# Hand-synchronised Bass kernel for a graph-attention layer and an int8-style FFN over 16 four-graph tiles: full first version

A Trainium2 kernel in raw Bass, reviewed for correctness before it was run.

## The reference

~~~python
import numpy as np
import jax
import jax.numpy as jnp
def _softmax(x, axis=-1):
    return jax.nn.softmax(x, axis=axis)
def _gelu(x):
    return jax.nn.gelu(x, approximate=True)
def _silu(x):
    return jax.nn.silu(x)
def _sigmoid(x):
    return jax.nn.sigmoid(x)
def _layernorm(x, axis=-1, eps=1e-05):
    m = jnp.mean(x, axis=axis, keepdims=True)
    v = jnp.var(x, axis=axis, keepdims=True)
    return (x - m) / jnp.sqrt(v + eps)
def _scatter_add(tgt, idx, src, axis=0):
    return tgt.at[idx].add(src)
def _segment_sum(src, seg, n):
    return jax.ops.segment_sum(src, seg, n)
kernel_name = 'mk_adj_ffn_d1_adj_r2_c7a965'
def setup_inputs(seed: int=0):
    np.random.seed(seed)
    _w = jnp.asarray
    def _rec_inputs():
        import jax
        import jax.numpy as jnp
        _gk = jax.random.key(seed)
        x = 7.22e-05 + 1 * jax.random.normal(jax.random.fold_in(_gk, 1), (64, 128, 512), jnp.float32)
        _w = (1.0 + jnp.arange(128, dtype=jnp.float32)) ** (-0.5)
        _w = _w / _w.mean()
        _pij = jnp.clip(0.125 * _w[:, None] * _w[None, :], 0.0, 1.0)
        _a = jax.random.uniform(jax.random.fold_in(_gk, 2), (128, 128)) < _pij
        _a = jnp.logical_or(_a, jnp.eye(128, dtype=bool))
        _af = _a.astype(jnp.float32)
        adj = _af
        return (x, adj)
    x, adj = _rec_inputs()
    def _L0_gnn_setup():
        import jax, jax.numpy as jnp
        import numpy as np
        EPS = 1e-08
        def _row_stochastic_causal(A, causal_mask):
            A = A * causal_mask
            deg = jnp.maximum(A.sum(axis=-1, keepdims=True), EPS)
            return A / deg
        key = jax.random.key(seed)
        k = jax.random.split(key, 5)
        B, N, D = (4, 1024, 512)
        s = 1.0 / np.sqrt(D)
        h = jax.random.normal(k[0], (B, N, D), dtype=jnp.float32)
        W_lang = jax.random.normal(k[1], (D, D), dtype=jnp.float32) * s
        W_grav = jax.random.normal(k[2], (D, D), dtype=jnp.float32) * s
        W_V = jax.random.normal(k[3], (D, D), dtype=jnp.float32) * s
        W_O = jax.random.normal(k[4], (D, D), dtype=jnp.float32) * s
        causal_mask = jnp.tril(jnp.ones((N, N), dtype=jnp.float32))
        gate_logit = jnp.zeros((), jnp.float32)
        log_sigma = jnp.zeros((), jnp.float32)
        return {'h': h, 'causal_mask': causal_mask, 'W_lang': W_lang, 'W_grav': W_grav, 'W_V': W_V, 'W_O': W_O, 'gate_logit': gate_logit, 'log_sigma': log_sigma}
    _L0_gnn_all = _L0_gnn_setup()
    _L0_gnn_in = {k: v for k, v in _L0_gnn_all.items() if k in ('W_lang', 'W_grav', 'W_V', 'W_O', 'gate_logit', 'log_sigma')}
    del _L0_gnn_all
    def _L0_ffn_setup():
        import jax, jax.numpy as jnp
        import numpy as np
        INT8_MAX = 127.0
        def _absmax_scale(x, axes):
            amax = jnp.max(jnp.abs(x), axis=axes, keepdims=True)
            return jnp.maximum(amax, 1e-12) / INT8_MAX
        key = jax.random.key(seed)
        k1, k2 = jax.random.split(key)
        lhs = jax.random.normal(k1, (4, 4096, 512), dtype=jnp.float32)
        rhs = jax.random.normal(k2, (512, 512), dtype=jnp.float32)
        return {'lhs': lhs, 'rhs': rhs}
    _L0_ffn_all = _L0_ffn_setup()
    _L0_ffn_in = {k: v for k, v in _L0_ffn_all.items() if k in ('rhs',)}
    del _L0_ffn_all
    return {'x': x, 'adj': adj, 'L0_gnn_W_lang': _L0_gnn_in['W_lang'], 'L0_gnn_W_grav': _L0_gnn_in['W_grav'], 'L0_gnn_W_V': _L0_gnn_in['W_V'], 'L0_gnn_W_O': _L0_gnn_in['W_O'], 'L0_gnn_gate_logit': _L0_gnn_in['gate_logit'], 'L0_gnn_log_sigma': _L0_gnn_in['log_sigma'], 'L0_ffn_rhs': _L0_ffn_in['rhs']}
def reference(x, adj, L0_gnn_W_lang, L0_gnn_W_grav, L0_gnn_W_V, L0_gnn_W_O, L0_gnn_gate_logit, L0_gnn_log_sigma, L0_ffn_rhs):
    import jax
    import jax.numpy as jnp
    def _L0_gnn_ref(h, causal_mask, W_lang, W_grav, W_V, W_O, gate_logit, log_sigma):
        import jax, jax.numpy as jnp
        import numpy as np
        EPS = 1e-08
        def _row_stochastic_causal(A, causal_mask):
            A = A * causal_mask
            deg = jnp.maximum(A.sum(axis=-1, keepdims=True), EPS)
            return A / deg
        z_l = jnp.einsum('bnd,ed->bne', h, W_lang)
        z_g = jnp.einsum('bnd,ed->bne', h, W_grav)
        v = jnp.einsum('bnd,ed->bne', h, W_V)
        N = h.shape[-2]
        not_eye = 1.0 - jnp.eye(N, dtype=h.dtype)
        zn = z_l / jnp.maximum(jnp.linalg.norm(z_l, axis=-1, keepdims=True), EPS)
        A_l = jnp.maximum(jnp.einsum('bnd,bmd->bnm', zn, zn), 0.0) * not_eye
        sq = jnp.sum(z_g * z_g, axis=-1, keepdims=True)
        d2 = jnp.maximum(sq + jnp.swapaxes(sq, -1, -2) - 2.0 * jnp.einsum('bnd,bmd->bnm', z_g, z_g), 0.0)
        sigma = jnp.exp(log_sigma)
        A_g = jnp.exp(-d2 / (2.0 * sigma * sigma)) * not_eye
        K_l = _row_stochastic_causal(A_l, causal_mask)
        K_g = _row_stochastic_causal(A_g, causal_mask)
        w_l = jax.nn.sigmoid(gate_logit)
        K = w_l * K_l + (1.0 - w_l) * K_g
        out = jnp.einsum('bnm,bmd->bnd', K, v)
        return jnp.einsum('bnd,ed->bne', out, W_O)
    def _L0_ffn_ref(lhs, rhs):
        import jax, jax.numpy as jnp
        import numpy as np
        INT8_MAX = 127.0
        def _absmax_scale(x, axes):
            amax = jnp.max(jnp.abs(x), axis=axes, keepdims=True)
            return jnp.maximum(amax, 1e-12) / INT8_MAX
        lhs_scale = _absmax_scale(lhs, (2,))
        rhs_scale = _absmax_scale(rhs, (0,))
        q_lhs = jnp.clip(jnp.round(lhs / lhs_scale), -INT8_MAX, INT8_MAX).astype(jnp.int8)
        q_rhs = jnp.clip(jnp.round(rhs / rhs_scale), -INT8_MAX, INT8_MAX).astype(jnp.int8)
        acc = jax.lax.dot_general(q_lhs, q_rhs, (((2,), (0,)), ((), ())), preferred_element_type=jnp.int32)
        return acc.astype(jnp.float32) * lhs_scale * rhs_scale
    x = x + _L0_gnn_ref(_layernorm(x, axis=-1), adj, L0_gnn_W_lang, L0_gnn_W_grav, L0_gnn_W_V, L0_gnn_W_O, L0_gnn_gate_logit, L0_gnn_log_sigma)
    x = x + _L0_ffn_ref(_layernorm(x, axis=-1), L0_ffn_rhs)
    return x
_drawn_inputs = setup_inputs
def setup_inputs(seed=0):
    import zlib
    import numpy as np
    out = dict(_drawn_inputs(seed))
    spreads = {}
    factors = {}
    for name, (base, spread) in spreads.items():
        noise = np.random.default_rng([zlib.crc32(name.encode()), seed]).standard_normal(out[name].shape)
        drawn = base * np.exp(spread * noise) if base else spread * noise
        out[name] = jnp.asarray(drawn.astype(out[name].dtype))
    for name, factor in factors.items():
        out[name] = (out[name] * factor).astype(out[name].dtype)
    return out
~~~

## The kernel

A first version; none has passed the check yet.

The kernel fuses layernorm, the two-branch graph mixing (cosine and Gaussian adjacency), the residual, a second layernorm and the quantised matmul. It pipelines these over 16 tiles of four graphs. W_V and W_O are folded into one matrix, and fp32 precision is kept by splitting operands into float32r high and low parts. PSUM is a six-bank ring plus two Gram banks, with the waits for bank reuse derived from a slot table. x tiles are prefetched into a three-slot ring, and all ordering is by explicit semaphores.

~~~python
from contextlib import ExitStack
import concourse.bass as bass
from concourse import mybir
ALU = mybir.AluOpType
ACT = mybir.ActivationFunctionType
AX_X = mybir.AxisListType.X
F32 = mybir.dt.float32
F32R = mybir.dt.float32r
BF16 = mybir.dt.bfloat16
RMAX = bass.bass_isa.ReduceOp.absmax
P = 128
G = 4
LN_EPS = 1e-5
EPS = 1e-8
INT8_MAX = 127.0
QSCALE_MIN = 1e-12
MAGIC = 1.5 * 2.0 ** 23
XRING = 3
SLOTS = ([("zl", 0, "cur"), ("zl", 1, "cur"), ("inv", 0, "prev"), ("zl", 2, "cur"), ("zl", 3, "cur"),
          ("zg", 0, "cur"), ("kT", 0, "prev"), ("zg", 1, "cur")]
         + [("kv", g, "prev") for g in range(G)]
         + [("zg", 2, "cur"), ("zg", 3, "cur"), ("v", 0, "cur"), ("v", 1, "cur"), ("v", 2, "cur"),
            ("qT", 0, "prev"), ("v", 3, "cur"), ("qT", 1, "prev")]
         + [("hT", k, "next") for k in range(4)]
         + [("ffn", g, "prev") for g in range(G)])
RING = 6
BANK = {(name, k): n % RING for n, (name, k, _) in enumerate(SLOTS)}
PRO_SLOTS = [(w, k) for w in ("wl", "wg", "wo", "wvo", "hT0") for k in range(4)]
PRO_BANK = {s: n % RING for n, s in enumerate(PRO_SLOTS)}
def adj_gnn_ffn_kernel(nc, x, adj, w_lang, w_grav, w_v, w_o, gate_logit, log_sigma, ffn_rhs, out):
    B, N, D = x.shape
    assert N == P and D == 4 * P and B % G == 0
    C = D // P
    T = B // G
    x_rows = x.rearrange("(t g) n d -> n t g d", g=G)
    out_rows = out.rearrange("(t g) n d -> n t g d", g=G)
    def stages_of(i):
        if not isinstance(i, int):
            return {"prev", "cur", "next"}
        s = set()
        if i > 0:
            s.add("prev")
        if i < T:
            s.add("cur")
        if i < T - 1:
            s.add("next")
        return s
    with ExitStack() as ctx:
        def sb(name, shape, dt=F32):
            return ctx.enter_context(nc.sbuf_tensor(name, shape, dt))
        def sem(name):
            return ctx.enter_context(nc.semaphore(name))
        ident = sb("ident", [P, P])
        ident_bf = sb("ident_bf", [P, P], BF16)
        zeros = sb("zeros", [P, P])
        wl_hi, wl_lo = sb("wl_hi", [P, C, D], F32R), sb("wl_lo", [P, C, D], F32R)
        wg_hi, wg_lo = sb("wg_hi", [P, C, D], F32R), sb("wg_lo", [P, C, D], F32R)
        wvo_hi, wvo_lo = sb("wvo_hi", [P, C, D], F32R), sb("wvo_lo", [P, C, D], F32R)
        q_rhs = sb("q_rhs", [P, C, D], BF16)
        rhs_scale = sb("rhs_scale", [P, D])
        edge_mask = sb("edge_mask", [P, N])
        adj_sb = sb("adj_sb", [P, N])
        off_diag = sb("off_diag", [P, N])
        minus_half = sb("minus_half", [P, 2 * G])
        magic = sb("magic", [P, 1])
        gate = sb("gate", [P, 4])
        sigma = sb("sigma", [P, 2])
        xr = sb("xr", [P, XRING, G, D])
        h = sb("h", [P, G, D])
        hT_hi, hT_lo = sb("hT_hi", [P, C, G * N], F32R), sb("hT_lo", [P, C, G * N], F32R)
        zlT, zgT = sb("zlT", [P, C, G * N]), sb("zgT", [P, C, G * N])
        v_hi, v_lo = sb("v_hi", [P, G, D], F32R), sb("v_lo", [P, G, D], F32R)
        x1 = sb("x1", [P, G, D])
        cen = sb("cen", [P, G, D])
        q = sb("q", [P, G, D], BF16)
        qT = sb("qT", [P, G, C, N], BF16)
        y = sb("y", [P, G, D])
        diag = sb("diag", [P, 2 * G, N])
        gm = sb("gm", [P, G, N])
        e_raw = sb("e_raw", [P, G, N])
        ae = sb("ae", [P, 2 * G, N])
        kmat = sb("kmat", [P, G, N])
        kT_hi, kT_lo = sb("kT_hi", [P, G * N], F32R), sb("kT_lo", [P, G * N], F32R)
        st1, st2 = sb("st1", [P, G, 6]), sb("st2", [P, G, 6])
        mv1, mv2 = sb("mv1", [P, G, 2]), sb("mv2", [P, G, 2])
        ve1, ve2 = sb("ve1", [P, G]), sb("ve2", [P, G])
        rstd1, rstd2 = sb("rstd1", [P, G]), sb("rstd2", [P, G])
        sq = sb("sq", [P, 2 * G])
        sq_floor = sb("sq_floor", [P, G])
        rr = sb("rr", [P, 2 * G])
        wr = sb("wr", [P, 2 * G])
        nhs = sb("nhs", [P, G])
        ebias = sb("ebias", [P, G])
        sums, deg, deg_f, deg_r, coef = (sb(n, [P, 2 * G]) for n in ("sums", "deg", "deg_f", "deg_r", "coef"))
        amax, amax_s, q_scale, q_inv, q_mul = (sb(n, [P, G]) for n in ("amax", "amax_s", "q_scale", "q_inv", "q_mul"))
        raw_l, raw_g, raw_o, raw_v, woT = zlT, zgT, x1, cen, y
        raw_rhs = xr[:, XRING - 1]
        rhs_amax, rhs_amax_all, rhs_inv = h[:, 0], h[:, 1], h[:, 2]
        ring = [ctx.enter_context(nc.psum_tensor(f"ring{b}", [P, 512], F32)) for b in range(RING)]
        gl = ctx.enter_context(nc.psum_tensor("gl", [P, G * N], F32))
        gg = ctx.enter_context(nc.psum_tensor("gg", [P, G * N], F32))
        def bank(name, k=0):
            return ring[BANK[(name, k)]]
        x_loaded, w_loaded, rhs_loaded, small_loaded = sem("x_loaded"), sem("w_loaded"), sem("rhs_loaded"), sem("small_loaded")
        w_names = ("wl", "wg", "wo", "wv")
        w_in = {n: sem(f"w_in_{n}") for n in w_names}
        const_set, ident_set = sem("const_set"), sem("ident_set")
        pro_done = sem("pro_done")
        pro_hi, pro_lo = sem("pro_hi"), sem("pro_lo")
        mask_set, gate_set, gate_exp = sem("mask_set"), sem("gate_set"), sem("gate_exp")
        rhs_steps, rhs_all = sem("rhs_steps"), sem("rhs_all")
        zl_done, zg_done, v_done, hT_done = sem("zl_done"), sem("zg_done"), sem("v_done"), sem("hT_done")
        gl_done, gg_done, inv_done, sqb_done = sem("gl_done"), sem("gg_done"), sem("inv_done"), sem("sqb_done")
        kT_done, kv_done, qT_done, ffn_done = sem("kT_done"), sem("kv_done"), sem("qT_done"), sem("ffn_done")
        zl_out, zg_out = sem("zl_out"), sem("zg_out")
        v_hi_out, v_lo_out, hT_hi_out, hT_lo_out = sem("v_hi_out"), sem("v_lo_out"), sem("hT_hi_out"), sem("hT_lo_out")
        kT_hi_out, kT_lo_out, qT_out = sem("kT_hi_out"), sem("kT_lo_out"), sem("qT_out")
        diag_ready, sq_ready, sqf_ready, nhs_ready = sem("diag_ready"), sem("sq_ready"), sem("sqf_ready"), sem("nhs_ready")
        gm_ready, r_ready, ebias_ready, wr_ready = sem("gm_ready"), sem("r_ready"), sem("ebias_ready"), sem("wr_ready")
        exp_ready, ae_ready, sums_ready = sem("exp_ready"), sem("ae_ready"), sem("sums_ready")
        deg_ready, degf_ready, degr_ready, coef_ready = sem("deg_ready"), sem("degf_ready"), sem("degr_ready"), sem("coef_ready")
        aes_ready, k_ready = sem("aes_ready"), sem("k_ready")
        st1_ready, mv1_ready, ve1_ready, rstd1_ready, h_ready = (sem(n) for n in ("st1_ready", "mv1_ready", "ve1_ready", "rstd1_ready", "h_ready"))
        x1_ready, st2_ready, mv2_ready, ve2_ready, rstd2_ready = (sem(n) for n in ("x1_ready", "st2_ready", "mv2_ready", "ve2_ready", "rstd2_ready"))
        cen_ready, amax_ready, amaxs_ready = sem("cen_ready"), sem("amax_ready"), sem("amaxs_ready")
        qscale_ready, qinv_ready, qmul_ready, qround_ready, q_ready = (sem(n) for n in ("qscale_ready", "qinv_ready", "qmul_ready", "qround_ready", "q_ready"))
        ffn_out, ffn_scaled, y_ready, stored = sem("ffn_out"), sem("ffn_scaled"), sem("y_ready"), sem("stored")
        def rows(ap):
            return ap.unsqueeze(2).to_broadcast([P, ap.shape[1], N])
        def per_graph(ap, n=G):
            return ap.unsqueeze(1).to_broadcast([P, n, N])
        def graphs(ap):
            return ap.rearrange("p (g n) -> p g n", g=G)
        read_by = {}
        for k in range(C):
            read_by["zl", k] = (zl_out, C, k + 1)
            read_by["zg", k] = (zg_out, C, k + 1)
            read_by["v", k] = (v_lo_out, G, k + 1)
            read_by["kv", k] = (x1_ready, G, k + 1)
            read_by["hT", k] = (hT_lo_out, C, k + 1)
            read_by["ffn", k] = (ffn_out, G, k + 1)
        read_by["inv", 0] = (ae_ready, 2, 1)
        read_by["kT", 0] = (kT_lo_out, 1, 1)
        read_by["qT", 0], read_by["qT", 1] = (qT_out, 2, 1), (qT_out, 2, 2)
        pro_read_by = {}
        for k in range(C):
            pro_read_by["wl", k] = (pro_lo, k + 1)
            pro_read_by["wg", k] = (pro_lo, C + k + 1)
            pro_read_by["wo", k] = (pro_hi, 2 * C + k + 1)
            pro_read_by["wvo", k] = (pro_lo, 2 * C + k + 1)
            pro_read_by["hT0", k] = (hT_lo_out, k + 1)
        def last_read(i, name, k):
            b = BANK[name, k]
            at = SLOTS.index(next(s for s in SLOTS if s[:2] == (name, k)))
            for step, before in ((i, SLOTS[:at]), (i - 1, SLOTS)):
                if isinstance(step, int) and step < 0:
                    break
                for name2, k2, stage in reversed(before):
                    if BANK[name2, k2] == b and stage in stages_of(step):
                        sm, per, n = read_by[name2, k2]
                        tile = step + {"prev": -1, "cur": 0, "next": 1}[stage]
                        return sm, per * tile + n
            return pro_read_by[[s for s in PRO_SLOTS if PRO_BANK[s] == b][-1]]
        def steps(eng, body, end=T - 1):
            body(0)
            body(1)
            with eng.Fori(2, end) as i:
                body(i)
            for i in range(end, T + 1):
                body(i)
        block = ctx.enter_context(nc.Block())
        @block.sync
        def _(sp):
            sp.dma_start(adj_sb[:], adj).then_inc(small_loaded, 16)
            sp.dma_start(gate[:, 0:1], gate_logit.rearrange("(a b) -> a b", a=1).to_broadcast([P, 1])).then_inc(small_loaded, 16)
            sp.dma_start(sigma[:, 0:1], log_sigma.rearrange("(a b) -> a b", a=1).to_broadcast([P, 1])).then_inc(small_loaded, 16)
            for name, dst, src in (("wl", raw_l, w_lang), ("wg", raw_g, w_grav), ("wo", raw_o, w_o), ("wv", raw_v, w_v)):
                sp.dma_start(dst[:], src.rearrange("(c p) d -> p c d", p=P)).then_inc(w_in[name], 16)
            sp.dma_start(xr[:, 0], x_rows[:, 0]).then_inc(x_loaded, 16)
            sp.dma_start(raw_rhs, ffn_rhs.rearrange("(c p) f -> p c f", p=P)).then_inc(rhs_loaded, 16)
            sp.dma_start(xr[:, 1], x_rows[:, 1]).then_inc(x_loaded, 16)
            def body(i):
                if not isinstance(i, int) or i + 2 < T:
                    if isinstance(i, int) and i == 0:
                        sp.wait_ge(rhs_steps, 3 + C)
                    else:
                        sp.wait_ge(x1_ready, G * i)
                    slot = (i + 2) % XRING
                    sp.dma_start(xr[:, bass.ds(slot, 1)].rearrange("p a g d -> p (a g) d"),
                                 x_rows[:, bass.ds(i + 2, 1)].rearrange("p a g d -> p (a g) d")).then_inc(x_loaded, 16)
                if "prev" in stages_of(i):
                    t = i - 1
                    sp.wait_ge(y_ready, G * (t + 1))
                    sp.dma_start(out_rows[:, bass.ds(t, 1)].rearrange("p a g d -> p (a g) d"), y[:]).then_inc(stored, 16)
            steps(sp, body, end=T - 2)
            sp.wait_ge(stored, 16 * T)
        @block.tensor
        def _(pe):
            def split_product(dst, lhs, rhs, k_range):
                n = 0
                last = 3 * len(k_range) - 1
                for k in k_range:
                    for a, b in ((0, 0), (0, 1), (1, 0)):
                        mm = nc.tensor.matmul(dst, lhs(a, k), rhs(b, k), start=(n == 0), stop=(n == last))
                        n += 1
                return mm
            pe.wait_ge(ident_set, 3)
            def pro_slot(name, k):
                n = PRO_SLOTS.index((name, k))
                if n >= RING:
                    pe.wait_ge(*pro_read_by[PRO_SLOTS[n - RING]])
                return ring[PRO_BANK[name, k]]
            for name, raw in (("wl", raw_l), ("wg", raw_g), ("wo", raw_o)):
                pe.wait_ge(w_in[name], 16)
                for k in range(C):
                    dst = pro_slot(name, k)
                    for e in range(C):
                        mm = nc.tensor.transpose(dst[:, e * P:(e + 1) * P], raw[:, e, k * P:(k + 1) * P], ident[:])
                    mm.then_inc(pro_done, 1)
            pe.wait_ge(w_in["wv"], 16)
            pe.wait_ge(pro_hi, 3 * C)
            for k in range(C):
                dst = pro_slot("wvo", k)
                for e in range(C):
                    mm = nc.tensor.matmul(dst[:], raw_v[:, e, k * P:(k + 1) * P], woT[:, e, :], start=(e == 0), stop=(e == C - 1))
                mm.then_inc(pro_done, 1)
            def rows_T(t, slot):
                pe.wait_ge(h_ready, G * (t + 1))
                for k in range(C):
                    dst = slot(k)
                    for g in range(G):
                        mm = nc.tensor.transpose(dst[:, g * N:(g + 1) * N], h[:, g, k * P:(k + 1) * P], ident[:])
                    mm.then_inc(hT_done, 1)
            rows_T(0, lambda k: pro_slot("hT0", k))
            pe.wait_ge(pro_lo, 3 * C)
            pe.wait_ge(pro_hi, 4 * C)
            def body(i):
                now = stages_of(i)
                t = i - 1
                def slot(name, k=0):
                    pe.wait_ge(*last_read(i, name, k))
                    return bank(name, k)
                def z_chunk(name, e):
                    if "cur" not in now:
                        return
                    w = (wl_hi, wl_lo) if name == "zl" else (wg_hi, wg_lo)
                    hT = (hT_hi, hT_lo)
                    dst = slot(name, e)
                    split_product(dst[:], lambda a, k: w[a][:, k, e * P:(e + 1) * P], lambda b, k: hT[b][:, k, :],
                                  range(C)).then_inc(zl_done if name == "zl" else zg_done, 1)
                def v_rows(g):
                    if "cur" not in now:
                        return
                    w = (wvo_hi, wvo_lo)
                    hT = (hT_hi, hT_lo)
                    dst = slot("v", g)
                    split_product(dst[:], lambda a, k: hT[a][:, k, g * N:(g + 1) * N], lambda b, k: w[b][:, k, :],
                                  range(C)).then_inc(v_done, 1)
                if "cur" in now:
                    pe.wait_ge(hT_lo_out, C * (i + 1))
                z_chunk("zl", 0)
                z_chunk("zl", 1)
                if "prev" in now:
                    dst = slot("inv")
                    pe.wait_ge(r_ready, t + 1)
                    for g in range(G):
                        mm = nc.tensor.transpose(dst[:, g * N:(g + 1) * N], rr[:, g:g + 1].to_broadcast([P, N]), ident[:])
                    mm.then_inc(inv_done, 1)
                    pe.wait_ge(nhs_ready, t + 1)
                    pe.wait_ge(diag_ready, 2 * (t + 1))
                    for g in range(G):
                        mm = nc.tensor.matmul(gg[:, g * N:(g + 1) * N], nhs[:, g:g + 1].to_broadcast([P, P]), ident[:],
                                              start=False, stop=(g == G - 1), skip_group_check=True)
                    mm.then_inc(sqb_done, 1)
                z_chunk("zl", 2)
                z_chunk("zl", 3)
                z_chunk("zg", 0)
                if "prev" in now:
                    dst = slot("kT")
                    pe.wait_ge(k_ready, t + 1)
                    for g in range(G):
                        mm = nc.tensor.transpose(dst[:, g * N:(g + 1) * N], kmat[:, g, :], ident[:])
                    mm.then_inc(kT_done, 1)
                z_chunk("zg", 1)
                if "prev" in now:
                    pe.wait_ge(kT_lo_out, t + 1)
                    pe.wait_ge(v_lo_out, G * (t + 1))
                    kT, v = (kT_hi, kT_lo), (v_hi, v_lo)
                    for g in range(G):
                        dst = slot("kv", g)
                        split_product(dst[:], lambda a, k: kT[a][:, k * N:(k + 1) * N], lambda b, k: v[b][:, k, :],
                                      range(g, g + 1)).then_inc(kv_done, 1)
                z_chunk("zg", 2)
                z_chunk("zg", 3)
                v_rows(0)
                v_rows(1)
                v_rows(2)
                def q_T(half):
                    if "prev" not in now:
                        return
                    dst = slot("qT", half)[:].bitcast(BF16)
                    pe.wait_ge(q_ready, G * t + 2 * half + 2)
                    for j in range(2):
                        for k in range(C):
                            at = (j * C + k) * N
                            mm = nc.tensor.transpose(dst[:, at:at + N], q[:, 2 * half + j, k * P:(k + 1) * P], ident_bf[:])
                    mm.then_inc(qT_done, 1)
                q_T(0)
                v_rows(3)
                q_T(1)
                if "next" in now:
                    rows_T(i + 1, lambda k: slot("hT", k))
                if "prev" in now:
                    for g in range(G):
                        dst = slot("ffn", g)
                        pe.wait_ge(qT_out, 2 * t + g // 2 + 1)
                        for k in range(C):
                            mm = nc.tensor.matmul(dst[:], qT[:, g, k, :], q_rhs[:, k, :], start=(k == 0), stop=(k == C - 1))
                        mm.then_inc(ffn_done, 1)
                if "cur" in now:
                    for zT, z_out, dst, done, before in ((zlT, zl_out, gl, gl_done, gm_ready), (zgT, zg_out, gg, gg_done, exp_ready)):
                        pe.wait_ge(z_out, C * (i + 1))
                        if "prev" in now:
                            pe.wait_ge(before, (t + 1) * (1 if before is gm_ready else G))
                        for g in range(G):
                            for k in range(C):
                                zc = zT[:, k, g * N:(g + 1) * N]
                                mm = nc.tensor.matmul(dst[:, g * N:(g + 1) * N], zc, zc, start=(g == 0 and k == 0),
                                                      stop=(g == G - 1 and k == C - 1), skip_group_check=True)
                        mm.then_inc(done, 1)
            steps(pe, body)
        @block.scalar
        def _(act):
            def hi_part(dst, src):
                return nc.scalar.activation(dst, src, ACT.Copy)
            act.wait_ge(small_loaded, 48)
            nc.scalar.activation(gate[:, 1:2], gate[:, 0:1], ACT.Exp, scale=-1.0).then_inc(gate_exp, 1)
            nc.scalar.activation(sigma[:, 1:2], sigma[:, 0:1], ACT.Exp, scale=-2.0).then_inc(gate_exp, 1)
            n = 0
            for name, dst in (("wl", wl_hi), ("wg", wg_hi), ("wo", woT), ("wvo", wvo_hi)):
                for k in range(C):
                    act.wait_ge(pro_done, n + 1)
                    n += 1
                    ins = hi_part(dst[:, k, :], ring[PRO_BANK[(name, k)]][:])
                    ins.then_inc(pro_hi, 1)
            for k in range(C):
                act.wait_ge(hT_done, k + 1)
                hi_part(hT_hi[:, k, :], ring[PRO_BANK[("hT0", k)]][:]).then_inc(hT_hi_out, 1)
            def body(i):
                now = stages_of(i)
                t = i - 1
                def z_out(name, e):
                    if "cur" not in now:
                        return
                    done, out_sem, zT = (zl_done, zl_out, zlT) if name == "zl" else (zg_done, zg_out, zgT)
                    act.wait_ge(done, C * i + e + 1)
                    nc.scalar.activation(zT[:, e, :], bank(name, e)[:], ACT.Copy).then_inc(out_sem, 1)
                def v_out(g):
                    if "cur" not in now:
                        return
                    act.wait_ge(v_done, G * i + g + 1)
                    hi_part(v_hi[:, g, :], bank("v", g)[:]).then_inc(v_hi_out, 1)
                def q_round(g):
                    if "prev" not in now:
                        return
                    act.wait_ge(qmul_ready, 2 * t + g // 2 + 1)
                    nc.scalar.activation(cen[:, g, :], cen[:, g, :], ACT.Identity, scale=q_mul[:, g:g + 1],
                                         bias=magic[:]).then_inc(qround_ready, 1)
                z_out("zl", 0)
                z_out("zl", 1)
                if "prev" in now:
                    act.wait_ge(sqb_done, t + 1)
                    act.wait_ge(ebias_ready, t + 1)
                    for g in range(G):
                        nc.scalar.activation(e_raw[:, g, :], gg[:, g * N:(g + 1) * N], ACT.Exp, scale=sigma[:, 1:2],
                                             bias=ebias[:, g:g + 1]).then_inc(exp_ready, 1)
                z_out("zl", 2)
                z_out("zl", 3)
                z_out("zg", 0)
                if "prev" in now:
                    act.wait_ge(kT_done, t + 1)
                    hi_part(kT_hi[:], bank("kT")[:]).then_inc(kT_hi_out, 1)
                z_out("zg", 1)
                z_out("zg", 2)
                z_out("zg", 3)
                v_out(0)
                q_round(0)
                q_round(1)
                v_out(1)
                q_round(2)
                q_round(3)
                v_out(2)
                v_out(3)
                if "next" in now:
                    for k in range(C):
                        act.wait_ge(hT_done, C * (i + 1) + k + 1)
                        hi_part(hT_hi[:, k, :], bank("hT", k)[:]).then_inc(hT_hi_out, 1)
                if "prev" in now:
                    if not (isinstance(i, int) and i == 1):
                        act.wait_ge(stored, 16 * t)
                    for g in range(G):
                        act.wait_ge(ffn_done, G * t + g + 1)
                        nc.scalar.activation(y[:, g, :], bank("ffn", g)[:], ACT.Copy, scale=q_scale[:, g:g + 1]).then_inc(ffn_out, 1)
            steps(act, body)
        @block.vector
        def _(dve):
            def lo_part(dst, src, hi):
                return nc.vector.tensor_tensor(dst, src, hi.bitcast(F32), ALU.subtract)
            nc.vector.memset(minus_half[:], -0.5).then_inc(const_set, 1)
            nc.vector.memset(magic[:], MAGIC).then_inc(const_set, 1)
            nc.vector.memset(rr[:], 1.0).then_inc(const_set, 1)
            nc.vector.memset(wr[:], 1.0).then_inc(const_set, 1)
            def ln_stats(src, st, mv, st_sem, mv_sem, n0, gs):
                for j, g in enumerate(gs):
                    nc.vector.bn_stats(st[:, g, :], src(g)).then_inc(st_sem, 1)
                for j, g in enumerate(gs):
                    dve.wait_ge(st_sem, n0 + j + 1)
                    nc.vector.bn_aggr(mv[:, g, :], st[:, g, :]).then_inc(mv_sem, 1)
            def tile_x(t, g):
                return xr[:, bass.ds(t % XRING, 1), g].rearrange("p a d -> p (a d)")
            def ln1(t, part):
                if part < 2:
                    if part == 0:
                        dve.wait_ge(x_loaded, 16 * (t + 1))
                    ln_stats(lambda g: tile_x(t, g), st1, mv1, st1_ready, mv1_ready, G * t + 2 * part, (2 * part, 2 * part + 1))
                else:
                    dve.wait_ge(rstd1_ready, t + 1)
                    for g in range(G):
                        nc.vector.tensor_scalar(h[:, g, :], tile_x(t, g), mv1[:, g, 0:1], rstd1[:, g:g + 1],
                                                ALU.subtract, ALU.mult).then_inc(h_ready, 1)
            dve.wait_ge(const_set, 4)
            dve.wait_ge(gate_exp, 2)
            nc.vector.tensor_scalar(gate[:, 1:2], gate[:, 1:2], 1.0, None, ALU.add).then_inc(gate_set, 1)
            dve.wait_ge(gate_set, 1)
            nc.vector.reciprocal(gate[:, 2:3], gate[:, 1:2]).then_inc(gate_set, 1)
            dve.wait_ge(gate_set, 2)
            nc.vector.tensor_scalar(gate[:, 3:4], gate[:, 2:3], -1.0, 1.0, ALU.mult, ALU.add).then_inc(gate_set, 1)
            dve.wait_ge(gate_set, 3)
            nc.vector.tensor_scalar(wr[:, G:], wr[:, G:], gate[:, 3:4], None, ALU.mult).then_inc(gate_set, 1)
            dve.wait_ge(ident_set, 3)
            nc.vector.tensor_scalar(off_diag[:], ident[:], -1.0, 1.0, ALU.mult, ALU.add).then_inc(mask_set, 1)
            dve.wait_ge(mask_set, 1)
            nc.vector.tensor_tensor(edge_mask[:], adj_sb[:], off_diag[:], ALU.mult).then_inc(mask_set, 1)
            n = 0
            for name, hi, lo in (("wl", wl_hi, wl_lo), ("wg", wg_hi, wg_lo)):
                for k in range(C):
                    n += 1
                    dve.wait_ge(pro_hi, n)
                    b = PRO_BANK[(name, k)]
                    lo_part(lo[:, k, :], ring[b][:], hi[:, k, :]).then_inc(pro_lo, 1)
            dve.wait_ge(rhs_loaded, 16)
            nc.vector.tensor_reduce(rhs_amax, raw_rhs.rearrange("p c f -> p f c"), AX_X, ALU.max,
                                    apply_absolute_value=True).then_inc(rhs_steps, 1)
            dve.wait_ge(rhs_all, 1)
            nc.vector.tensor_scalar(rhs_scale[:], rhs_amax_all, QSCALE_MIN, 1.0 / INT8_MAX, ALU.max, ALU.mult).then_inc(rhs_steps, 1)
            dve.wait_ge(rhs_steps, 2)
            nc.vector.reciprocal(rhs_inv, rhs_scale[:]).then_inc(rhs_steps, 1)
            dve.wait_ge(rhs_steps, 3)
            for k in range(C):
                nc.vector.tensor_tensor(raw_rhs[:, k, :], raw_rhs[:, k, :], rhs_inv, ALU.mult).then_inc(mask_set, 1)
                dve.wait_ge(mask_set, 3 + 3 * k)
                nc.vector.tensor_scalar(raw_rhs[:, k, :], raw_rhs[:, k, :], MAGIC, -MAGIC, ALU.add, ALU.add).then_inc(mask_set, 1)
                dve.wait_ge(mask_set, 4 + 3 * k)
                nc.vector.tensor_scalar(q_rhs[:, k, :], raw_rhs[:, k, :], INT8_MAX, -INT8_MAX, ALU.min, ALU.max).then_inc(rhs_steps, 1)
                nc.vector.memset(zeros[:, 0:1], 0.0).then_inc(mask_set, 1)
            dve.wait_ge(rhs_steps, 3 + C)
            ln1(0, 0)
            ln1(0, 1)
            ln1(0, 2)
            for k in range(C):
                n += 1
                dve.wait_ge(pro_hi, 3 * C + k + 1)
                b = PRO_BANK[("wvo", k)]
                lo_part(wvo_lo[:, k, :], ring[b][:], wvo_hi[:, k, :]).then_inc(pro_lo, 1)
            for k in range(C):
                dve.wait_ge(hT_hi_out, k + 1)
                b = PRO_BANK[("hT0", k)]
                lo_part(hT_lo[:, k, :], ring[b][:], hT_hi[:, k, :]).then_inc(hT_lo_out, 1)
            def body(i):
                now = stages_of(i)
                t = i - 1
                if "prev" in now:
                    dve.wait_ge(gl_done, t + 1)
                    nc.vector.tensor_tensor(diag[:, 0:G], graphs(gl[:]), per_graph(ident[:]), ALU.mult).then_inc(diag_ready, 1)
                    dve.wait_ge(gg_done, t + 1)
                    nc.vector.tensor_tensor(diag[:, G:], graphs(gg[:]), per_graph(ident[:]), ALU.mult).then_inc(diag_ready, 1)
                    dve.wait_ge(diag_ready, 2 * (t + 1))
                    nc.vector.tensor_reduce(sq[:], diag[:], AX_X, ALU.add).then_inc(sq_ready, 1)
                    dve.wait_ge(sq_ready, t + 1)
                    nc.vector.tensor_scalar(sq_floor[:], sq[:, 0:G], EPS * EPS, None, ALU.max).then_inc(sqf_ready, 1)
                    nc.vector.tensor_scalar(nhs[:], sq[:, G:], -0.5, None, ALU.mult).then_inc(nhs_ready, 1)
                    nc.vector.scalar_tensor_tensor(gm[:], graphs(gl[:]), 0.0, per_graph(edge_mask[:]), ALU.max, ALU.mult).then_inc(gm_ready, 1)
                    dve.wait_ge(nhs_ready, t + 1)
                    nc.vector.tensor_scalar(ebias[:], nhs[:], sigma[:, 1:2], None, ALU.mult).then_inc(ebias_ready, 1)
                    dve.wait_ge(r_ready, t + 1)
                    nc.vector.tensor_scalar(wr[:, 0:G], rr[:, 0:G], gate[:, 2:3], None, ALU.mult).then_inc(wr_ready, 1)
                if "next" in now:
                    ln1(i + 1, 0)
                if "prev" in now:
                    dve.wait_ge(inv_done, t + 1)
                    dve.wait_ge(gm_ready, t + 1)
                    nc.vector.tensor_tensor(ae[:, 0:G], graphs(bank("inv")[:]), gm[:], ALU.mult).then_inc(ae_ready, 1)
                    dve.wait_ge(exp_ready, G * (t + 1))
                    nc.vector.scalar_tensor_tensor(ae[:, G:], e_raw[:], 1.0, per_graph(edge_mask[:]), ALU.min, ALU.mult).then_inc(ae_ready, 1)
                    nc.vector.tensor_reduce(sums[:], ae[:], AX_X, ALU.add).then_inc(sums_ready, 1)
                    dve.wait_ge(sums_ready, t + 1)
                    nc.vector.tensor_tensor(deg[:], sums[:], rr[:], ALU.mult).then_inc(deg_ready, 1)
                    dve.wait_ge(deg_ready, t + 1)
                    nc.vector.tensor_scalar(deg_f[:], deg[:], EPS, None, ALU.max).then_inc(degf_ready, 1)
                    dve.wait_ge(degf_ready, t + 1)
                    nc.vector.reciprocal(deg_r[:], deg_f[:]).then_inc(degr_ready, 1)
                    dve.wait_ge(degr_ready, t + 1)
                    dve.wait_ge(wr_ready, t + 1)
                    nc.vector.tensor_tensor(coef[:], deg_r[:], wr[:], ALU.mult).then_inc(coef_ready, 1)
                    dve.wait_ge(coef_ready, t + 1)
                    nc.vector.tensor_tensor(ae[:], ae[:], rows(coef[:]), ALU.mult).then_inc(aes_ready, 1)
                    dve.wait_ge(aes_ready, t + 1)
                    nc.vector.tensor_tensor(kmat[:], ae[:, 0:G], ae[:, G:], ALU.add).then_inc(k_ready, 1)
                if "next" in now:
                    ln1(i + 1, 1)
                if "prev" in now:
                    dve.wait_ge(kT_hi_out, t + 1)
                    lo_part(kT_lo[:], bank("kT")[:], kT_hi[:]).then_inc(kT_lo_out, 1)
                if "next" in now:
                    ln1(i + 1, 2)
                def x1_rows(half):
                    for g in (2 * half, 2 * half + 1):
                        if g == 0 and not (isinstance(i, int) and i == 1):
                            dve.wait_ge(y_ready, G * t)
                        dve.wait_ge(kv_done, G * t + g + 1)
                        nc.vector.tensor_tensor(x1[:, g, :], bank("kv", g)[:], tile_x(t, g), ALU.add).then_inc(x1_ready, 1)
                    ln_stats(lambda g: x1[:, g, :], st2, mv2, st2_ready, mv2_ready, G * t + 2 * half, (2 * half, 2 * half + 1))
                    for g in (2 * half, 2 * half + 1):
                        dve.wait_ge(mv2_ready, G * t + g + 1)
                        nc.vector.tensor_scalar(cen[:, g, :], x1[:, g, :], mv2[:, g, 0:1], None, ALU.subtract).then_inc(cen_ready, 1)
                    for g in (2 * half, 2 * half + 1):
                        dve.wait_ge(cen_ready, G * t + g + 1)
                        nc.vector.tensor_reduce(amax[:, g:g + 1], cen[:, g, :], AX_X, ALU.max, apply_absolute_value=True).then_inc(amax_ready, 1)
                    s = slice(2 * half, 2 * half + 2)
                    n = 2 * t + half + 1
                    dve.wait_ge(rstd2_ready, n)
                    dve.wait_ge(amax_ready, G * t + 2 * half + 2)
                    nc.vector.tensor_tensor(amax_s[:, s], amax[:, s], rstd2[:, s], ALU.mult).then_inc(amaxs_ready, 1)
                    dve.wait_ge(amaxs_ready, n)
                    nc.vector.tensor_scalar(q_scale[:, s], amax_s[:, s], QSCALE_MIN, 1.0 / INT8_MAX, ALU.max, ALU.mult).then_inc(qscale_ready, 1)
                    dve.wait_ge(qscale_ready, n)
                    nc.vector.reciprocal(q_inv[:, s], q_scale[:, s]).then_inc(qinv_ready, 1)
                    dve.wait_ge(qinv_ready, n)
                    nc.vector.tensor_tensor(q_mul[:, s], q_inv[:, s], rstd2[:, s], ALU.mult).then_inc(qmul_ready, 1)
                def q_rows(half):
                    for g in (2 * half, 2 * half + 1):
                        dve.wait_ge(qround_ready, G * t + g + 1)
                        nc.vector.tensor_scalar(q[:, g, :], cen[:, g, :], -MAGIC, INT8_MAX, ALU.add, ALU.min).then_inc(q_ready, 1)
                def v_lo_rows(g):
                    if "cur" not in now:
                        return
                    dve.wait_ge(v_hi_out, G * i + g + 1)
                    lo_part(v_lo[:, g, :], bank("v", g)[:], v_hi[:, g, :]).then_inc(v_lo_out, 1)
                def qT_rows(half):
                    dve.wait_ge(qT_done, 2 * t + half + 1)
                    nc.vector.tensor_scalar(qT[:, 2 * half:2 * half + 2].rearrange("p g c n -> p (g c n)"),
                                            bank("qT", half)[:].bitcast(BF16), -INT8_MAX, None, ALU.max).then_inc(qT_out, 1)
                if "prev" in now:
                    x1_rows(0)
                    x1_rows(1)
                v_lo_rows(0)
                if "prev" in now:
                    q_rows(0)
                v_lo_rows(1)
                if "prev" in now:
                    q_rows(1)
                v_lo_rows(2)
                if "prev" in now:
                    qT_rows(0)
                v_lo_rows(3)
                if "prev" in now:
                    qT_rows(1)
                if "next" in now:
                    for k in range(C):
                        dve.wait_ge(hT_hi_out, C * (i + 1) + k + 1)
                        lo_part(hT_lo[:, k, :], bank("hT", k)[:], hT_hi[:, k, :]).then_inc(hT_lo_out, 1)
            steps(dve, body)
        @block.gpsimd
        def _(pool):
            nc.gpsimd.memset(zeros[:], 0.0).then_inc(ident_set, 1)
            pool.wait_ge(ident_set, 1)
            nc.gpsimd.affine_select(out=ident[:], in_=zeros[:], compare_op=ALU.not_equal, fill=1.0, base=0,
                                    pattern=[[-1, P]], channel_multiplier=1).then_inc(ident_set, 1)
            pool.wait_ge(ident_set, 2)
            nc.gpsimd.tensor_copy(ident_bf[:], ident[:]).then_inc(ident_set, 1)
            def power(mv, ve, rstd, ve_sem, rstd_sem, s, n):
                nc.gpsimd.tensor_scalar(ve[:, s], mv[:, s, 1], LN_EPS, 1.0, ALU.add, ALU.mult).then_inc(ve_sem, 1)
                pool.wait_ge(ve_sem, n)
                nc.gpsimd.tensor_tensor(rstd[:, s], ve[:, s], minus_half[:, s], ALU.pow).then_inc(rstd_sem, 1)
            pool.wait_ge(const_set, 4)
            pool.wait_ge(rhs_steps, 1)
            nc.gpsimd.partition_all_reduce(rhs_amax_all, rhs_amax, P, RMAX).then_inc(rhs_all, 1)
            pool.wait_ge(mv1_ready, G)
            power(mv1, ve1, rstd1, ve1_ready, rstd1_ready, slice(0, G), 1)
            def body(i):
                now = stages_of(i)
                t = i - 1
                if "prev" in now:
                    pool.wait_ge(sqf_ready, t + 1)
                    nc.gpsimd.tensor_tensor(rr[:, 0:G], sq_floor[:], minus_half[:, 0:G], ALU.pow).then_inc(r_ready, 1)
                if "next" in now:
                    pool.wait_ge(mv1_ready, G * (i + 2))
                    power(mv1, ve1, rstd1, ve1_ready, rstd1_ready, slice(0, G), i + 2)
                if "prev" in now:
                    for half in range(2):
                        pool.wait_ge(mv2_ready, G * t + 2 * half + 2)
                        power(mv2, ve2, rstd2, ve2_ready, rstd2_ready, slice(2 * half, 2 * half + 2), 2 * t + half + 1)
                    for g in range(G):
                        pool.wait_ge(ffn_out, G * t + g + 1)
                        nc.gpsimd.tensor_tensor(y[:, g, :], y[:, g, :], rhs_scale[:], ALU.mult).then_inc(ffn_scaled, 1)
                        pool.wait_ge(ffn_scaled, G * t + g + 1)
                        nc.gpsimd.tensor_tensor(y[:, g, :], y[:, g, :], x1[:, g, :], ALU.add).then_inc(y_ready, 1)
            steps(pool, body)
_INS = ['x', 'adj', 'L0_gnn_W_lang', 'L0_gnn_W_grav', 'L0_gnn_W_V', 'L0_gnn_W_O', 'L0_gnn_gate_logit',
        'L0_gnn_log_sigma', 'L0_ffn_rhs']
_OUTS = [((64, 128, 512), 'float32')]
def kernel(**inputs):
    import numpy as _np
    import concourse.bacc as _bacc
    from concourse import mybir as _mybir
    from concourse.bass_utils import run_bass_kernel_spmd as _run
    nc = _bacc.Bacc("TRN2", target_bir_lowering=False, num_devices=1)
    arrays, args = {}, []
    for name in _INS:
        a = _np.ascontiguousarray(inputs[name])
        arrays[f"in_{name}_dram"] = a
        args.append(nc.dram_tensor(f"in_{name}_dram", a.shape, _mybir.dt.from_np(a.dtype), kind="ExternalInput").ap())
    for i, (shape, dtype) in enumerate(_OUTS):
        dt = _mybir.dt.from_np(_np.dtype(dtype))
        args.append(nc.dram_tensor(f"out_{i}_dram", shape, dt, kind="ExternalOutput").ap())
    adj_gnn_ffn_kernel(nc, *args)
    r = _run(nc, [arrays], core_ids=[0])
    got = tuple(r.results[0][f"out_{i}_dram"] for i in range(len(_OUTS)))
    return got[0]
~~~

## The check

The check is the build for the chip, then a run in the instruction-level simulator with its race detector on. The run must end, and the outputs must be finite and agree with the reference within bounds. The ways it can end:

A. it passes
B. a data race: two accesses to the same memory (SBUF, PSUM or DRAM) that nothing orders, a PSUM bank conflict among them
C. a semaphore race: a wait that different increments can meet, or an increment or clear that is not ordered with a wait and can change what the wait sees
D. deadlock or hang: instructions wait on each other for ever, whether the build finds the cycle, the simulator stops, or the run times out
E. NaN or inf turns up in an output or on the way
F. wrong values: finite, but they differ from the reference by more than the check allows
G. a read of memory that was never written or still holds another tile's data, or an access out of bounds
H. the build refuses the kernel: no space, an operand or instruction that the hardware rules do not allow, or a check of the builder such as low-precision accumulation
I. the chip stops the program with an error

## The review, before the run

**Checked and found safe**

- Space: the SBUF tensors come to about 193 KB per partition, and PSUM uses 6 + 2 banks of 2 KiB. Both fit.
- Ring banks: 28 slots modulo 6 were traced through `last_read`. Examples are `kT` on bank 0 after `zl0` (`zl_out`), `kv0` on bank 2 after `inv` (`ae_ready` 2t+1), `ffn2` after `hT0` (`hT_lo_out`), and next-step `zl0` after `ffn0`. Steps 0, 1 and T pick existing users.
- Gram banks: the single `start` at g=0, k=0 clears the bank, and later columns overwrite. `gg` is extended only after `diag_ready`, and both banks are reused only after `gm_ready` and `exp_ready`.
- Aliases: `raw_l`/`zlT`, `raw_o`/`x1`, `raw_v`/`cen`, `woT`/`y` and `raw_rhs`/`xr[:, 2]` are each rewritten only after a semaphore that follows their last reader.
- `rhs_steps` reaches 3 + C = 7. `mask_set` steps by 3 per k and matches its waits.
- Deadlock: PE, ACT, DVE and Pool program orders were walked through a full step without finding a cycle.
- Stores: tile t's DMA depends on `ffn_out`, which ACT produces after `stored >= 16*t`, so only one store is in flight.
- Numerics: int8 products sum below 2^24, so PSUM is exact. `exp` underflows to 0 and the degree is floored. The folded W_V/W_O algebra and the transposes are right. `ascontiguousarray` turns the scalar inputs into shape (1,), as the rearrange needs.

**Doubtful: `x_loaded`**

SP issues `xr[:, 0]`, then rhs, then `xr[:, 1]` with no wait between them. Both x loads do `.then_inc(x_loaded, 16)`. Tile 2's load follows in `body(0)` after only `rhs_steps >= 7`, and DVE reaches that count before its first wait on `x_loaded`.

`ln1(0, 0)` then does `dve.wait_ge(x_loaded, 16 * (t + 1))`, which is 16, while up to 48 increments may have been issued. Tiles 0 and 2 can meet the wait for 32.

The Trainium skill's page "DMA: Bandwidth & Descriptors" says DMAs do not complete in issue order, even from one issuing engine. It asks for one semaphore per in-flight slot.

The weights follow that rule with `w_in[name]`, leaving `w_loaded` unused. x does not. In steady state x is clean, because load i+2 waits for `x1_ready >= 4*i`, which DVE reaches only after observing tile i+1's load. Only the first three loads are ambiguous, and they come first in time.

**Doubtful: DVE reading its own results**

Nearly every DVE read of a DVE result has a wait. Two do not:

- `tensor_reduce(sums[:], ae[:], ...)` directly follows the instruction that writes `ae[:, G:]`, with no wait on `ae_ready >= 2*(t+1)`. The matching `diag` reduction does wait on `diag_ready`.
- `ln_stats(lambda g: x1[:, g, :], ...)` runs `bn_stats` on rows just written by the add. DVE never waits on `x1_ready`.

The skill's VectorE page says the drain between DVE operations does not make a same-engine read after write safe. A detector holding engines to completion semaphores reports `ae` first, in `body(1)`. That is later than the prologue's `x_loaded` wait.

**Smaller doubts**

The loops rely on register-valued waits and on `% XRING` of a loop variable. The builder may refuse a form. Pool `pow` and float32r outputs from ACT and DVE look intended.

**Least trusted place:** the shared `x_loaded` counter over the first three x loads, with the unguarded `ae` to `sums` read close behind. If the detector takes DMAs on one queue as ordered, the failure becomes the data race instead.

Chances: A 0.07, B 0.37, C 0.42, D 0.02, E 0.01, F 0.03, G 0.01, H 0.06, I 0.01

Forecast: C

## The result

The version failed with a semaphore race.

~~~text
SemaphoreRace: DVE (I-1842) waits for semaphore $100 x_loaded >= 32, which can be met by SP (I-61) (incremented it to 32) and also by SP (I-63) (incremented it to 48): on hardware the wait may pass after either.
~~~

## The repair

A later version passed the same check. Against the failing version:

~~~diff
--- before.py
+++ after.py
@@ -63,6 +63,7 @@
         off_diag = sb("off_diag", [P, N])
         minus_half = sb("minus_half", [P, 2 * G])
         magic = sb("magic", [P, 1])
+        wait_slot = sb("wait_slot", [P, 1])
         gate = sb("gate", [P, 4])
         sigma = sb("sigma", [P, 2])
         xr = sb("xr", [P, XRING, G, D])
@@ -178,11 +179,13 @@
                 sp.dma_start(dst[:], src.rearrange("(c p) d -> p c d", p=P)).then_inc(w_in[name], 16)
             sp.dma_start(xr[:, 0], x_rows[:, 0]).then_inc(x_loaded, 16)
             sp.dma_start(raw_rhs, ffn_rhs.rearrange("(c p) f -> p c f", p=P)).then_inc(rhs_loaded, 16)
+            sp.wait_ge(st1_ready, 1)
             sp.dma_start(xr[:, 1], x_rows[:, 1]).then_inc(x_loaded, 16)
             def body(i):
                 if not isinstance(i, int) or i + 2 < T:
                     if isinstance(i, int) and i == 0:
                         sp.wait_ge(rhs_steps, 3 + C)
+                        sp.wait_ge(st1_ready, G + 1)
                     else:
                         sp.wait_ge(x1_ready, G * i)
                     slot = (i + 2) % XRING
@@ -410,19 +413,24 @@
             nc.vector.memset(magic[:], MAGIC).then_inc(const_set, 1)
             nc.vector.memset(rr[:], 1.0).then_inc(const_set, 1)
             nc.vector.memset(wr[:], 1.0).then_inc(const_set, 1)
-            def ln_stats(src, st, mv, st_sem, mv_sem, n0, gs):
-                for j, g in enumerate(gs):
+            def ln_stats(src, st, mv, ve, sems, t, half):
+                st_sem, mv_sem, ve_sem = sems
+                g0 = 2 * half
+                for g in (g0, g0 + 1):
                     nc.vector.bn_stats(st[:, g, :], src(g)).then_inc(st_sem, 1)
-                for j, g in enumerate(gs):
-                    dve.wait_ge(st_sem, n0 + j + 1)
+                dve.wait_ge(st_sem, G * t + g0 + 2)
+                nc.vector.memset(wait_slot[:], 0.0)
+                for g in (g0, g0 + 1):
                     nc.vector.bn_aggr(mv[:, g, :], st[:, g, :]).then_inc(mv_sem, 1)
+                dve.wait_ge(mv_sem, G * t + g0 + 2)
+                nc.vector.tensor_scalar(ve[:, g0:g0 + 2], mv[:, g0:g0 + 2, 1], LN_EPS, None, ALU.add).then_inc(ve_sem, 1)
             def tile_x(t, g):
                 return xr[:, bass.ds(t % XRING, 1), g].rearrange("p a d -> p (a d)")
             def ln1(t, part):
                 if part < 2:
                     if part == 0:
                         dve.wait_ge(x_loaded, 16 * (t + 1))
-                    ln_stats(lambda g: tile_x(t, g), st1, mv1, st1_ready, mv1_ready, G * t + 2 * part, (2 * part, 2 * part + 1))
+                    ln_stats(lambda g: tile_x(t, g), st1, mv1, ve1, (st1_ready, mv1_ready, ve1_ready), t, part)
                 else:
                     dve.wait_ge(rstd1_ready, t + 1)
                     for g in range(G):
@@ -502,6 +510,7 @@
                     nc.vector.tensor_tensor(ae[:, 0:G], graphs(bank("inv")[:]), gm[:], ALU.mult).then_inc(ae_ready, 1)
                     dve.wait_ge(exp_ready, G * (t + 1))
                     nc.vector.scalar_tensor_tensor(ae[:, G:], e_raw[:], 1.0, per_graph(edge_mask[:]), ALU.min, ALU.mult).then_inc(ae_ready, 1)
+                    dve.wait_ge(ae_ready, 2 * (t + 1))
                     nc.vector.tensor_reduce(sums[:], ae[:], AX_X, ALU.add).then_inc(sums_ready, 1)
                     dve.wait_ge(sums_ready, t + 1)
                     nc.vector.tensor_tensor(deg[:], sums[:], rr[:], ALU.mult).then_inc(deg_ready, 1)
@@ -529,7 +538,8 @@
                             dve.wait_ge(y_ready, G * t)
                         dve.wait_ge(kv_done, G * t + g + 1)
                         nc.vector.tensor_tensor(x1[:, g, :], bank("kv", g)[:], tile_x(t, g), ALU.add).then_inc(x1_ready, 1)
-                    ln_stats(lambda g: x1[:, g, :], st2, mv2, st2_ready, mv2_ready, G * t + 2 * half, (2 * half, 2 * half + 1))
+                    dve.wait_ge(x1_ready, G * t + 2 * half + 2)
+                    ln_stats(lambda g: x1[:, g, :], st2, mv2, ve2, (st2_ready, mv2_ready, ve2_ready), t, half)
                     for g in (2 * half, 2 * half + 1):
                         dve.wait_ge(mv2_ready, G * t + g + 1)
                         nc.vector.tensor_scalar(cen[:, g, :], x1[:, g, :], mv2[:, g, 0:1], None, ALU.subtract).then_inc(cen_ready, 1)
@@ -588,15 +598,13 @@
                                     pattern=[[-1, P]], channel_multiplier=1).then_inc(ident_set, 1)
             pool.wait_ge(ident_set, 2)
             nc.gpsimd.tensor_copy(ident_bf[:], ident[:]).then_inc(ident_set, 1)
-            def power(mv, ve, rstd, ve_sem, rstd_sem, s, n):
-                nc.gpsimd.tensor_scalar(ve[:, s], mv[:, s, 1], LN_EPS, 1.0, ALU.add, ALU.mult).then_inc(ve_sem, 1)
-                pool.wait_ge(ve_sem, n)
-                nc.gpsimd.tensor_tensor(rstd[:, s], ve[:, s], minus_half[:, s], ALU.pow).then_inc(rstd_sem, 1)
             pool.wait_ge(const_set, 4)
             pool.wait_ge(rhs_steps, 1)
             nc.gpsimd.partition_all_reduce(rhs_amax_all, rhs_amax, P, RMAX).then_inc(rhs_all, 1)
-            pool.wait_ge(mv1_ready, G)
-            power(mv1, ve1, rstd1, ve1_ready, rstd1_ready, slice(0, G), 1)
+            def rstd1_rows(t):
+                pool.wait_ge(ve1_ready, 2 * (t + 1))
+                nc.gpsimd.tensor_tensor(rstd1[:], ve1[:], minus_half[:, 0:G], ALU.pow).then_inc(rstd1_ready, 1)
+            rstd1_rows(0)
             def body(i):
                 now = stages_of(i)
                 t = i - 1
@@ -604,12 +612,12 @@
                     pool.wait_ge(sqf_ready, t + 1)
                     nc.gpsimd.tensor_tensor(rr[:, 0:G], sq_floor[:], minus_half[:, 0:G], ALU.pow).then_inc(r_ready, 1)
                 if "next" in now:
-                    pool.wait_ge(mv1_ready, G * (i + 2))
-                    power(mv1, ve1, rstd1, ve1_ready, rstd1_ready, slice(0, G), i + 2)
+                    rstd1_rows(i + 1)
                 if "prev" in now:
                     for half in range(2):
-                        pool.wait_ge(mv2_ready, G * t + 2 * half + 2)
-                        power(mv2, ve2, rstd2, ve2_ready, rstd2_ready, slice(2 * half, 2 * half + 2), 2 * t + half + 1)
+                        s = slice(2 * half, 2 * half + 2)
+                        pool.wait_ge(ve2_ready, 2 * t + half + 1)
+                        nc.gpsimd.tensor_tensor(rstd2[:, s], ve2[:, s], minus_half[:, s], ALU.pow).then_inc(rstd2_ready, 1)
                     for g in range(G):
                         pool.wait_ge(ffn_out, G * t + g + 1)
                         nc.gpsimd.tensor_tensor(y[:, g, :], y[:, g, :], rhs_scale[:], ALU.mult).then_inc(ffn_scaled, 1)
~~~

## Which parts matter

Each of these was run through the same check:

- only the part of the repair at lines 66 to 66 (from `gate = sb("gate", [P, 4])`) of the failing version: failed with a semaphore race, as before
- only the part of the repair at lines 181 to 186 (from `sp.dma_start(xr[:, 1], x_rows[:, 1]).then_inc(x_loaded, 16)`) of the failing version: failed with a data race ("RaceCondition: Single-core race (core 0) / READ(ae) without proper synchronization with prior op WRITE(ae) which is DVE instruction #90, but this READ is only synchronized with DVE instructions through #87. / Prior Instruction I-1900 : DVE TensorTensor wait:S[gm_ready]>=1 out=[dt.float32@ae_set:[[1024, 128], [1, 512]]] in=[dt.float32@ring2_set:[[512, 128], [1, 512]], dt.float32@gm_set:[[512, 128], [1, 512]]] op=AluOpType.mult  update:S[ae_ready]++1")
- only the part of the repair at lines 505 to 505 (from `nc.vector.tensor_reduce(sums[:], ae[:], AX_X, ALU.add).then_inc(sums_r`) of the failing version: failed with a semaphore race, as before
- only the part of the repair at lines 598 to 612 (from `pool.wait_ge(mv1_ready, G)`) of the failing version: deadlocked ("DeadlockException: Deadlock detected! / simulate(): machine quiescent with 41 timeline(s) still parked — deadlock: /   core 0 I-1465: parked on SemWait { wait: SyncWait { sync_type: semaphore, id: 121, ant_name: Some("hT_done"), wait_mode: sem_ge_imm, wait_value: Some(1), wait_reg: None }, receive_overhead_ns: 8 }")
- the repair without its part at lines 181 to 186 (from `sp.dma_start(xr[:, 1], x_rows[:, 1]).then_inc(x_loaded, 16)`) of the failing version: failed with a semaphore race, as before
- the repair without its part at lines 505 to 505 (from `nc.vector.tensor_reduce(sums[:], ae[:], AX_X, ALU.add).then_inc(sums_r`) of the failing version: failed with a data race ("RaceCondition: Single-core race (core 0) / READ(ae) without proper synchronization with prior op WRITE(ae) which is DVE instruction #100, but this READ is only synchronized with DVE instructions through #98. / Prior Instruction I-1910 : DVE TensorTensor wait:S[gm_ready]>=1 out=[dt.float32@ae_set:[[1024, 128], [1, 512]]] in=[dt.float32@ring2_set:[[512, 128], [1, 512]], dt.float32@gm_set:[[512, 128], [1, 512]]] op=AluOpType.mult  update:S[ae_ready]++1")

## Why

**The fault**

One counter, `x_loaded`, serves every x load, and the first three loads are not separated from the waits that count them. SP issues `sp.dma_start(xr[:, 0], x_rows[:, 0]).then_inc(x_loaded, 16)` and then `sp.dma_start(xr[:, 1], x_rows[:, 1]).then_inc(x_loaded, 16)`. In `body(0)` it issues tile 2's load after only `sp.wait_ge(rhs_steps, 3 + C)`. In issue order these take the counter to 16, 32 and 48.

`rhs_steps` reaches 7 before DVE runs `ln1(0, 0)`, so tile 2's load is released before DVE has waited on `x_loaded` at all. DVE's wait for 32 comes later: `ln1(i + 1, 0)` in `body(0)` calls `dve.wait_ge(x_loaded, 16 * (t + 1))` with t = 1. Nothing orders tile 2's increment after that wait. That is the message: the wait for 32 "can be met by" the increment to 32 (tile 1) and by the one to 48 (tile 2).

Later loads are clean. Load i+2 waits for `x1_ready >= G * i`, and DVE reaches that count in `body(i)` after `ln1(i + 1, 0)`. Of the loads issued in `body`, only load 2, at i = 0, lacks such an edge; load 1, issued before `body`, lacks one too.

**The repair**

The part at lines 181 to 186 removes the fault. `sp.wait_ge(st1_ready, G + 1)` holds load 2 until the fifth `bn_stats` of layernorm 1 is done. Tile 0 supplies four, so the fifth is tile 1's first, which stands after the wait for 32. `sp.wait_ge(st1_ready, 1)` does the same for load 1 and the wait for 16.

This is a cure: the later increment can no longer exist when the earlier wait is evaluated. Applied alone, this part ends the semaphore race. The repair without it fails with a semaphore race, as before.

**A second fault behind it**

With the loads ordered, the check stops at a data race on `ae`. `tensor_reduce(sums[:], ae[:], ...)` reads what DVE has just written, with no wait on `ae_ready`. The added `dve.wait_ge(ae_ready, 2 * (t + 1))` cures that, and the repair without it fails with the `ae` race. Alone, it leaves the semaphore race.

**Parts unrelated to the reported failure**

- `wait_slot` alone changes nothing.
- The Pool part alone deadlocks. In code order, DVE runs `ln1(0, 2)` and waits for `rstd1_ready`, while Pool must first pass `pool.wait_ge(ve1_ready, 2 * (t + 1))`. In the failing version only Pool's `power` increments `ve1_ready`, and this part removes the calls to it. So `h` is never written, PE never transposes it, and ACT parks on `hT_done >= 1`. That shows only that this part needs the new `ln_stats`.

**Not settled**

- Why the tool named the wait for 32 and not the wait for 16.
- Whether `sp.wait_ge(st1_ready, 1)` is needed by itself.
- Whether the `x1_ready` wait before `ln_stats`, the inserted `memset` or the move of the epsilon add to DVE is needed for the check. None was run separately, except the Pool half of that move, whose deadlock does not settle it.
- Whether one semaphore per x slot would pass: not run.

## On a chip

It could do harm. The Trainium skill's "DMA: Bandwidth & Descriptors" says DMAs from one issuing engine need not complete in order, and that a later DMA's per-engine increments can fill an earlier one's count on a shared semaphore. DVE could then run `bn_stats` on parts of `xr[:, 1]` that have not landed; how often is not shown.

## The review in hindsight

The forecast and the cause were right. The deciding step was placing tile 2's release against DVE's order: its load follows "after only `rhs_steps >= 7`, and DVE reaches that count before its first wait on `x_loaded`". The review paired this with the steady-state check that `x1_ready >= 4*i` already protects later loads, which narrowed the fault to the first three.

It also found the second fault, the unguarded `ae` read, and put it later in time. The run with only the load ordering applied confirms that.

One detail differed. When it placed the `ae` read in time, the review named "the prologue's `x_loaded` wait", which is the wait for 16. The tool named the wait for 32 in `body(0)`. The review listed that wait too, and gave tiles 0 and 2 as loads that can meet it without tile 1, which the code also allows; the tool named the increments to 32 and to 48, tiles 1 and 2. The letter does not depend on this.

## What to carry to other kernels

When several DMAs in flight share one semaphore, check for each wait whether the first increment beyond its count can be issued before that wait has passed and before its issuer has itself waited for the increments counted; if it can, suspect the wait. With one semaphore per buffer slot, make the same check for each slot. Check the prologue separately from the steady loop: here the loop's reuse wait gave the ordering, and the first loads had no counterpart. After one race is found, keep reading, because a checker that stops at the first can hide another, such as a same-engine read after write with no completion wait.
